# Moving the ring loads of the input image from the SP queue to the ACT queue in the token phase

A Trainium2 kernel in raw Bass, reviewed for correctness before it was run.

## The reference

~~~python
import numpy as np
import jax
import jax.numpy as jnp
def _softmax(x, axis=-1):
    return jax.nn.softmax(x, axis=axis)
def _gelu(x):
    return jax.nn.gelu(x, approximate=True)
def _silu(x):
    return jax.nn.silu(x)
def _sigmoid(x):
    return jax.nn.sigmoid(x)
def _layernorm(x, axis=-1, eps=1e-5):
    m = jnp.mean(x, axis=axis, keepdims=True)
    v = jnp.var(x, axis=axis, keepdims=True)
    return (x - m) / jnp.sqrt(v + eps)
def _scatter_add(tgt, idx, src, axis=0):
    return tgt.at[idx].add(src)
def _segment_sum(src, seg, n):
    return jax.ops.segment_sum(src, seg, n)
kernel_name = 'mk_metaformer_d1_conv_nchw128_570e5f'
def setup_inputs(seed: int = 0):
    np.random.seed(seed)
    _w = jnp.asarray
    def _rec_inputs():
        import jax
        import jax.numpy as jnp
        _gk = jax.random.key(seed)
        x = -3.91e-05 + 0.9999 * jax.random.normal(jax.random.fold_in(_gk, 1), (32, 128, 110, 110), jnp.float32)
        return x
    x = _rec_inputs()
    def _L0_conv_setup():
        import jax, jax.numpy as jnp
        import numpy as np
        C = 128
        H = 110
        K = 768
        NH = 8
        EPS_BN = 1e-05
        EPS_LN = 1e-05
        def make_pos(seq_len, dim):
            pos = np.arange(seq_len, dtype=np.float32)[:, None]
            div = np.exp(np.arange(0, dim, 2, dtype=np.float32) * -(np.log(10000.0) / dim))
            pe = np.zeros((seq_len, dim), dtype=np.float32)
            pe[:, 0::2] = np.sin(pos * div)
            pe[:, 1::2] = np.cos(pos * div)
            return jnp.asarray(pe)
        def _layernorm(t, g, b):
            mu = t.mean(-1, keepdims=True)
            var = t.var(-1, keepdims=True)
            return (t - mu) / jnp.sqrt(var + EPS_LN) * g + b
        key = jax.random.key(seed)
        ks = jax.random.split(key, 10)
        B = 32
        s = 0.05
        return {'x': jax.random.normal(ks[0], (B, C, H, H), jnp.float32), 'conv_w': jax.random.normal(ks[1], (1, C, 7, 7), jnp.float32) * s, 'conv_b': jnp.zeros((1,), jnp.float32), 'bn_g': jnp.ones((1,), jnp.float32), 'bn_b': jnp.zeros((1,), jnp.float32), 'bn_m': jnp.zeros((1,), jnp.float32), 'bn_v': jnp.ones((1,), jnp.float32), 'w_qkv': jax.random.normal(ks[2], (3 * C, C), jnp.float32) * s, 'b_qkv': jnp.zeros((3 * C,), jnp.float32), 'w_o': jax.random.normal(ks[3], (C, C), jnp.float32) * s, 'b_o': jnp.zeros((C,), jnp.float32), 'ln1_g': jnp.ones((C,), jnp.float32), 'ln1_b': jnp.zeros((C,), jnp.float32), 'w1': jax.random.normal(ks[4], (2 * C, C), jnp.float32) * s, 'b1': jnp.zeros((2 * C,), jnp.float32), 'w2': jax.random.normal(ks[5], (C, 2 * C), jnp.float32) * s, 'b2': jnp.zeros((C,), jnp.float32), 'ln2_g': jnp.ones((C,), jnp.float32), 'ln2_b': jnp.zeros((C,), jnp.float32)}
    _L0_conv_all = _L0_conv_setup()
    _L0_conv_in = {k: v for k, v in _L0_conv_all.items() if k in ('conv_w', 'conv_b', 'bn_g', 'bn_b', 'bn_m', 'bn_v', 'w_qkv', 'b_qkv', 'w_o', 'b_o', 'ln1_g', 'ln1_b', 'w1', 'b1', 'w2', 'b2', 'ln2_g', 'ln2_b', )}
    del _L0_conv_all
    def _L0_ffn_setup():
        import jax, jax.numpy as jnp
        import numpy as np
        B, S, D, E, H, O, K = (512, 2048, 128, 64, 512, 128, 8)
        key = jax.random.key(seed)
        k0, k1, k2, k3 = jax.random.split(key, 4)
        x = jax.random.normal(k0, (B, S, D), dtype=jnp.float32)
        gate_w = jax.random.normal(k1, (E, D), dtype=jnp.float32) * (1.0 / np.sqrt(D))
        gate_b = jnp.zeros((E,), dtype=jnp.float32)
        weight1 = jax.random.uniform(k2, (E, D + 1, H), dtype=jnp.float32, minval=-1.0, maxval=1.0) * (1.0 / np.sqrt(D + 1))
        weight2 = jax.random.uniform(k3, (E, H + 1, O), dtype=jnp.float32, minval=-1.0, maxval=1.0) * (1.0 / np.sqrt(H + 1))
        return {'x': x, 'gate_w': gate_w, 'gate_b': gate_b, 'weight1': weight1, 'weight2': weight2}
    _L0_ffn_all = _L0_ffn_setup()
    _L0_ffn_in = {k: v for k, v in _L0_ffn_all.items() if k in ('gate_w', 'gate_b', 'weight1', 'weight2', )}
    del _L0_ffn_all
    return {
        "x": x,
        "L0_conv_conv_w": _L0_conv_in["conv_w"],
        "L0_conv_conv_b": _L0_conv_in["conv_b"],
        "L0_conv_bn_g": _L0_conv_in["bn_g"],
        "L0_conv_bn_b": _L0_conv_in["bn_b"],
        "L0_conv_bn_m": _L0_conv_in["bn_m"],
        "L0_conv_bn_v": _L0_conv_in["bn_v"],
        "L0_conv_w_qkv": _L0_conv_in["w_qkv"],
        "L0_conv_b_qkv": _L0_conv_in["b_qkv"],
        "L0_conv_w_o": _L0_conv_in["w_o"],
        "L0_conv_b_o": _L0_conv_in["b_o"],
        "L0_conv_ln1_g": _L0_conv_in["ln1_g"],
        "L0_conv_ln1_b": _L0_conv_in["ln1_b"],
        "L0_conv_w1": _L0_conv_in["w1"],
        "L0_conv_b1": _L0_conv_in["b1"],
        "L0_conv_w2": _L0_conv_in["w2"],
        "L0_conv_b2": _L0_conv_in["b2"],
        "L0_conv_ln2_g": _L0_conv_in["ln2_g"],
        "L0_conv_ln2_b": _L0_conv_in["ln2_b"],
        "L0_ffn_gate_w": _L0_ffn_in["gate_w"],
        "L0_ffn_gate_b": _L0_ffn_in["gate_b"],
        "L0_ffn_weight1": _L0_ffn_in["weight1"],
        "L0_ffn_weight2": _L0_ffn_in["weight2"],
    }
def reference(x, L0_conv_conv_w, L0_conv_conv_b, L0_conv_bn_g, L0_conv_bn_b, L0_conv_bn_m, L0_conv_bn_v, L0_conv_w_qkv, L0_conv_b_qkv, L0_conv_w_o, L0_conv_b_o, L0_conv_ln1_g, L0_conv_ln1_b, L0_conv_w1, L0_conv_b1, L0_conv_w2, L0_conv_b2, L0_conv_ln2_g, L0_conv_ln2_b, L0_ffn_gate_w, L0_ffn_gate_b, L0_ffn_weight1, L0_ffn_weight2):
    import jax
    import jax.numpy as jnp
    def _L0_conv_ref(x, conv_w, conv_b, bn_g, bn_b, bn_m, bn_v, w_qkv, b_qkv, w_o, b_o, ln1_g, ln1_b, w1, b1, w2, b2, ln2_g, ln2_b):
        import jax, jax.numpy as jnp
        import numpy as np
        C = 128
        H = 110
        K = 768
        NH = 8
        EPS_BN = 1e-05
        EPS_LN = 1e-05
        def make_pos(seq_len, dim):
            pos = np.arange(seq_len, dtype=np.float32)[:, None]
            div = np.exp(np.arange(0, dim, 2, dtype=np.float32) * -(np.log(10000.0) / dim))
            pe = np.zeros((seq_len, dim), dtype=np.float32)
            pe[:, 0::2] = np.sin(pos * div)
            pe[:, 1::2] = np.cos(pos * div)
            return jnp.asarray(pe)
        def _layernorm(t, g, b):
            mu = t.mean(-1, keepdims=True)
            var = t.var(-1, keepdims=True)
            return (t - mu) / jnp.sqrt(var + EPS_LN) * g + b
        B = x.shape[0]
        y = jax.lax.conv_general_dilated(x, conv_w, window_strides=(1, 1), padding=[(15, 15), (15, 15)], rhs_dilation=(5, 5), dimension_numbers=('NCHW', 'OIHW', 'NCHW'))
        y = y + conv_b[None, :, None, None]
        scale = (bn_g / jnp.sqrt(bn_v + EPS_BN))[None, :, None, None]
        y = (y - bn_m[None, :, None, None]) * scale + bn_b[None, :, None, None]
        imp = jax.nn.sigmoid(jax.nn.gelu(y, approximate=False))
        xs = x * imp
        flat = imp[:, 0].reshape(B, -1)
        _, idx = jax.lax.top_k(flat, K)
        idx = jnp.sort(idx, axis=1)
        xf = xs.reshape(B, C, H * H).transpose(0, 2, 1)
        tokens = jnp.take_along_axis(xf, idx[:, :, None], axis=1)
        tokens = tokens + make_pos(H * H, C)[idx]
        qkv = tokens @ w_qkv.T + b_qkv
        q, k_, v = jnp.split(qkv, 3, axis=-1)
        hd = C // NH
        def heads(t):
            return t.reshape(B, K, NH, hd).transpose(0, 2, 1, 3)
        q, k_, v = (heads(q), heads(k_), heads(v))
        scores = jnp.einsum('bhqd,bhkd->bhqk', q, k_) * (1.0 / np.sqrt(hd)).astype(x.dtype)
        attn = jax.nn.softmax(scores, axis=-1)
        o = jnp.einsum('bhqk,bhkd->bhqd', attn, v).transpose(0, 2, 1, 3).reshape(B, K, C)
        o = o @ w_o.T + b_o
        t1 = _layernorm(tokens + o, ln1_g, ln1_b)
        ff = jax.nn.relu(t1 @ w1.T + b1) @ w2.T + b2
        t2 = _layernorm(t1 + ff, ln2_g, ln2_b)
        xf = xf.at[jnp.arange(B)[:, None], idx].set(t2)
        return xf.transpose(0, 2, 1).reshape(B, C, H, H)
    def _L0_ffn_ref(x, gate_w, gate_b, weight1, weight2):
        import jax, jax.numpy as jnp
        import numpy as np
        B, S, D, E, H, O, K = (512, 2048, 128, 64, 512, 128, 8)
        Bn, Sn, Dn = x.shape
        logits = jnp.einsum('bsd,ed->bse', x, gate_w) + gate_b
        probs = jax.nn.softmax(logits, axis=1)
        vals, idx = jax.lax.top_k(probs.transpose(0, 2, 1), K)
        topv = vals.transpose(0, 2, 1)
        topi = idx.transpose(0, 2, 1)
        flat_idx = topi.reshape(Bn, K * E)
        gathered = jnp.take_along_axis(x, flat_idx[:, :, None], axis=1)
        gathered = gathered.reshape(Bn, K, E, Dn)
        pooled = jnp.einsum('bked,bke->bed', gathered, topv)
        ones = jnp.ones((E, Bn, 1), dtype=x.dtype)
        h = jnp.concatenate([pooled.transpose(1, 0, 2), ones], axis=-1)
        h = jax.nn.gelu(jnp.einsum('ebd,edh->ebh', h, weight1), approximate=False)
        h = jnp.concatenate([h, ones], axis=-1)
        out = jnp.einsum('ebh,eho->ebo', h, weight2)
        out = out.transpose(1, 0, 2)
        weighted = jnp.einsum('beo,bke->bkeo', out, topv).reshape(Bn, K * E, O)
        outputs = jnp.zeros((Bn, Sn, O), dtype=x.dtype)
        outputs = outputs.at[jnp.arange(Bn)[:, None], flat_idx].add(weighted)
        return outputs
    def _gn(v, G=32, eps=1e-5):
        B_, C_, H_, W_ = v.shape
        g = v.reshape(B_, G, C_ // G, H_, W_)
        m = jnp.mean(g, axis=(2, 3, 4), keepdims=True)
        s = jnp.var(g, axis=(2, 3, 4), keepdims=True)
        return ((g - m) / jnp.sqrt(s + eps)).reshape(v.shape)
    def _ln_c(v, eps=1e-6):
        m = jnp.mean(v, axis=1, keepdims=True)
        s = jnp.var(v, axis=1, keepdims=True)
        return (v - m) / jnp.sqrt(s + eps)
    def _ln_t(v, eps=1e-5):
        m = jnp.mean(v, axis=-1, keepdims=True)
        s = jnp.var(v, axis=-1, keepdims=True)
        return (v - m) / jnp.sqrt(s + eps)
    def _to_tokens(v):
        B_, C_, H_, W_ = v.shape
        return v.reshape(B_, C_, H_ * W_).transpose(0, 2, 1)
    def _from_tokens(t, like):
        B_, C_, H_, W_ = like.shape
        return t.transpose(0, 2, 1).reshape(B_, C_, H_, W_)
    x = x + _L0_conv_ref(_ln_c(x), L0_conv_conv_w, L0_conv_conv_b, L0_conv_bn_g, L0_conv_bn_b, L0_conv_bn_m, L0_conv_bn_v, L0_conv_w_qkv, L0_conv_b_qkv, L0_conv_w_o, L0_conv_b_o, L0_conv_ln1_g, L0_conv_ln1_b, L0_conv_w1, L0_conv_b1, L0_conv_w2, L0_conv_b2, L0_conv_ln2_g, L0_conv_ln2_b)
    t = _to_tokens(x)
    t = t + _L0_ffn_ref(_ln_t(t), L0_ffn_gate_w, L0_ffn_gate_b, L0_ffn_weight1, L0_ffn_weight2)
    x = _from_tokens(t, x)
    return x
_drawn_inputs = setup_inputs
def setup_inputs(seed=0):
    import zlib
    import numpy as np
    out = dict(_drawn_inputs(seed))
    spreads = {'L0_conv_b_qkv': (0.0, 0.8),
     'L0_conv_b_o': (0.0, 2.0),
     'L0_conv_ln1_g': (1.0, 0.2),
     'L0_conv_ln1_b': (0.0, 0.548),
     'L0_conv_b1': (0.0, 0.8),
     'L0_conv_b2': (0.0, 0.512),
     'L0_conv_ln2_g': (1.0, 0.2),
     'L0_conv_ln2_b': (0.0, 0.567),
     'L0_ffn_gate_b': (0.0, 0.8)}
    factors = {'L0_conv_w_qkv': 5.607,
     'L0_conv_w_o': 4.916,
     'L0_ffn_gate_w': 8.0,
     'L0_ffn_weight1': 8.0,
     'L0_ffn_weight2': 8.0}
    for name, (base, spread) in spreads.items():
        noise = np.random.default_rng([zlib.crc32(name.encode()), seed]).standard_normal(out[name].shape)
        drawn = base * np.exp(spread * noise) if base else spread * noise
        out[name] = jnp.asarray(drawn.astype(out[name].dtype))
    for name, factor in factors.items():
        out[name] = (out[name] * factor).astype(out[name].dtype)
    return out
~~~

## The kernel before

This version passed the check below.

Parts that the change does not touch are left out, as marked.

~~~python
import numpy as np
import concourse.bass as bass
from concourse import mybir
from contextlib import ExitStack
F32 = mybir.dt.float32
BF16 = mybir.dt.bfloat16
U32 = mybir.dt.uint32
ALU = mybir.AluOpType
ACT = mybir.ActivationFunctionType
AX = mybir.AxisListType
C = 128
H = 110
NPIX = H * H
NLOADS = 25
TAPS, DIL, PAD = 7, 5, 15
NTAP = TAPS * TAPS
KTOK = 768
NCH = KTOK // 128
HALF = KTOK // 2
NH, HD = 8, 16
SLOTS = 6
KROWS = SLOTS * HD
E = 64
TOPE = 8
HID = 512
MAPS = NTAP + E
ROWS = NPIX + KTOK
NEG = -1.0e30
FAR = 3.0e7
GROUPS = -(-H // 4)
XRING = 5
SEARCH = 9
GRING = 13
BR = 22
AR = 11
NA = H // AR
DVE_PER, ACT_PER = 800, 20
C_ID, C_ONE, C_LT, C_SH = 0, 128, 256, 384
C_IOTA = C_SH + H + 2 * PAD
C_HROW = C_IOTA + 128
C_W = C_HROW + H
C_TH = C_W + 1
C_S1 = C_TH + 8
C_RAMP = C_S1 + 1
NCONST = C_RAMP + 7
# ... lines 46 to 91 left out
def combine(v, own, mv, bs, bh):
# ... lines 93 to 99 left out
    own.link(v.tensor_tensor(mv[:, :, 1], mv[:, :, 1], bh[:, :], ALU.add))
def hold(eng, sem):
    eng.sem_inc(sem, 1)
def token_phase(nc, B, io, scr, outer):
    ctx = ExitStack()
    with ctx:
        def sb(name, shape, dt=F32):
            return ctx.enter_context(nc.sbuf_tensor(name, shape, dt))
        sem = outer["sem"]
        K = outer["K"]
# ... lines 110 to 115 left out
        WG = sb("WG", [C, MAPS])
# ... lines 117 to 128 left out
        XR = [sb(f"XR{i}", [C, 4 * H]) for i in range(XRING)]
        XT = sb("XT", [H, H, C])
        PG = sb("PG", [H, H, MAPS])
        ST = sb("ST", [H, H, 6])
# ... lines 133 to 150 left out
        RH = RHf.rearrange("p h (j b) -> p h j b", b=6)
# ... lines 152 to 155 left out
        HT = [amem[:, 768 * i:768 * (i + 1)].rearrange("p (a n) -> p a n", a=2) for i in range(2)]
# ... lines 157 to 164 left out
        TT = sb("TT", [C, 2, HALF])
        V = sb("V", [128, NCH, NH, 32])
        omem = sb("omem", [128, KTOK])
        OE = [omem[:, HALF * i:HALF * (i + 1)] for i in range(2)]
        TM = omem[:, :].rearrange("p (c n) -> p c n", c=NCH)
        LS = omem[:, 0:NCH * E].rearrange("p (t e) -> p t e", e=E)
# ... lines 171 to 173 left out
        QS = qmem[:, :].bitcast(BF16).rearrange("p (h n) -> p h n", h=NH)
        KS = kmem[:, :].bitcast(BF16).rearrange("p (h n) -> p h n", h=NH)
        PR = [pmem[:, 768 * i:768 * (i + 1)].rearrange("p (a n) -> p a n", a=2) for i in range(4)]
        F = [omem[:, :], pmem[:, 0:768]]
        QP, KP = [pmem[:, 768 + 1152 * i:1920 + 1152 * i].bitcast(BF16).rearrange("p (a n) -> p a n", a=3)
                  for i in range(2)]
        PD = [outer["psum"][i] for i in range(2)]
        PS = [outer["psum2"][i] for i in range(2)]
        PO = [outer["psum"][2 + i] for i in range(2)]
# ... lines 183 to 192 left out
        act_own, dve_own = sem("act_own"), sem("dve_own")
        x_in = [sem(f"x_in{i}") for i in range(XRING)]
        x_per = [16 * len(range(i, GROUPS, XRING)) for i in range(XRING)]
        y_stored = [sem(f"y_stored{b}") for b in range(5)]
        names = """setup_done filled table_stored rows_ready xt_copied pg_copied maps_scaled conv_ready cnt_ready totals_ready thr_ready
# ... lines 198 to 202 left out
        S = {n: sem(n) for n in names}
        max_in = [sem(f"max_in{i}") for i in range(2)]
        def at(k, per, n):
            return k[0].times(per) + (k[1] * per + n)
        def number(k):
            return k[0].it + k[1]
        def rounds(eng, one):
# ... lines 210 to 220 left out
        def tap_rows(i):
            d = DIL * i - PAD
            return d, max(0, -d), min(H, H - d)
        TAP_ORDER = [3, 0, 1, 2, 4, 5, 6]
        TAP_LIST = [(i, j) for i in TAP_ORDER for j in range(TAPS)]
        MASK_AT, ROOT_AT, EQ_AT, CHOOSE_AT, SEL_AT, RANK_AT, CONV_AT, SPLIT_AT = 3, 1, 5, 14, 17, 20, 5, 22
        IMP_AT, HALF_AT, FACTOR_AT, TURN_MAX_AT = 26, 28, 31, 2
        TAPS_IN_SLOT = 3
        ROWS_IN_MAX = 40
        SEARCH_AT = {3 + 5 * i: i for i in range(SEARCH)}
        LIST_AT = {16 + 5 * i: 2 * i for i in range(NA // 2)}
        ROWS_IN_EXP = 28
        REST = ROWS_IN_MAX + ROWS_IN_EXP
# ... lines 234 to 236 left out
        def _(sp):
            loads = [(K[:, :], io["const"]), (WG[:, 0:NTAP], io["conv_w"]), (WG[:, NTAP:MAPS], io["gateT"]), (Wqkv[:, :], io["wqkvT"]),
                     (Wo[:, :], io["woT"]), (W1[:, :], io["w1T"]),
                     (W2[:, :, :], io["w2T"].rearrange("(b p) c -> p b c", p=128))]
            for n, key in enumerate(("ln1_g", "ln1_b", "ln2_g", "ln2_b")):
                loads.append((brow[:, n, :], io[key].partition_broadcast(128)))
            for n, key in enumerate(("bv", "b_o", "b2")):
                loads.append((bias[32 * n:32 * n + 1, :], io[key].rearrange("(a c) -> a c", a=1)))
            for n, key in enumerate(("bq", "bk", "b1a", "b1b")):
                loads.append((bcol[:, n:n + 1], io[key].rearrange("(p a) -> p a", a=1)))
            for half in range(2):
                loads.append((outer["gb"][half * E:(half + 1) * E, :], io["gate_b"].rearrange("(p a) -> p a", a=1)))
            for n, key in enumerate(("conv_b", "bn_g", "bn_b", "bn_m", "bn_v")):
                loads.append((bnp[:, n:n + 1], io[key].partition_broadcast(128)))
            assert len(loads) == NLOADS
            for dst, src in loads:
                sp.dma_start(dst, src).then_inc(wloaded, 16)
            sp.dma_start(current[NPIX:2 * NPIX, :], io["x"][0, :, :].rearrange("c (q n) -> (c q) n", q=110).rearrange(
                "a n -> (a n)").rearrange("(p c) -> p c", c=C)).then_inc(S["filled"], 16)
            sp.wait_ge(S["filled"], 16)
            def load(k, g):
                before = g - XRING if g >= XRING else GROUPS - 1 - (GROUPS - 1 - g) % XRING - GROUPS
                sp.wait_ge(S["rows_ready"], at(k, GROUPS, GROUPS + before + 1))
                m = min(4, H - 4 * g)
                sp.dma_start(XR[g % XRING][:, 0:m * H],
                             io["x"][bass.ds(number(k), 1), :, 4 * g * H:(4 * g + m) * H].rearrange("a c n -> (a c) n")
                             ).then_inc(x_in[g % XRING], 16)
            def copy_rows(k):
                for b in range(5):
                    sp.wait_ge(y_stored[b], at(k, 16, 16))
                    hold(sp, outer["sp_held"])
                sp.dma_start(table[bass.ds(k[0].times(ROWS) + k[1] * ROWS, NPIX), :].rearrange("(a n) c -> a (n c)", n=10),
                             current[bass.ds((number(k) & 1) * NPIX, NPIX), :].rearrange("(a n) c -> a (n c)", n=10)
                             ).then_inc(S["table_stored"], 16)
            def store_rows(k, b, two_back=None):
                if two_back is not None:
                    sp.wait_ge(S["table_stored"], at(two_back, 16, 16))
                    hold(sp, outer["sp_held"])
                sp.wait_ge(S["y_rows"], at(k, 5, b + 1))
                hold(sp, outer["sp_held"])
                sp.dma_start(current[bass.ds((number(k) & 1) * NPIX + b * BR * H, BR * H), :].rearrange(
                    "(h w) c -> w h c", w=H), XT[:, b * BR:(b + 1) * BR, :]).then_inc(y_stored[b], 16)
            def store_gate(k, b):
                sp.wait_ge(S["g_scaled"], at(k, 5, b + 1))
                hold(sp, outer["sp_held"])
                sp.dma_start(glog[bass.ds(number(k) // 2, 1), b * BR * H:(b + 1) * BR * H, bass.ds(number(k) & 1, 1), :
                                  ].rearrange("o (h w) a e -> w (o h a) e", w=H),
                             PG[:, b * BR:(b + 1) * BR, NTAP:MAPS]).then_inc(S["g_stored"], 16)
            def one(it, kn, kd, kl, ka, kp):
                if kn is not None:
                    for g in range(XRING):
                        load(kn, g)
                if kl is not None:
                    copy_rows(kl)
                if kd is not None:
                    store_rows(kd, 0, ka)
                    for b in range(5):
                        store_gate(kd, b)
                    store_rows(kd, 1)
                    store_rows(kd, 2)
                for g in range(XRING, GROUPS):
                    if kd is not None and g == XRING + 8:
                        store_rows(kd, 3)
                    if kd is not None and g == XRING + 15:
                        store_rows(kd, 4)
                    if kn is not None:
                        load(kn, g)
                if ka is not None:
                    sp.wait_ge(S["x1_ready"], at(ka, 1, 1))
                    hold(sp, outer["sp_held"])
                    sp.dma_start(table[bass.ds(ka[0].times(ROWS) + (ka[1] * ROWS + NPIX), KTOK), :].rearrange("(t p) c -> p t c", p=128),
                                 X1[:, :, :]).then_inc(S["tok_stored"], 16)
                    sp.wait_ge(S["sel_lg_ready"], at(ka, 1, 1))
                    hold(sp, outer["sp_held"])
                    sp.dma_start(glog[bass.ds(number(ka) // 2, 1), NPIX:ROWS, bass.ds(number(ka) & 1, 1), :].rearrange(
                        "o (t p) a e -> p (o t a) e", p=128), LS).then_inc(S["sel_lg_stored"], 16)
            rounds(sp, one)
            for b in range(5):
                sp.wait_ge(y_stored[b], B * 16)
            sp.wait_ge(S["table_stored"], B * 16)
            sp.wait_ge(S["tok_stored"], B * 16)
            sp.wait_ge(S["sel_lg_stored"], B * 16)
            sp.wait_ge(S["g_stored"], B * 80)
        @block.gpsimd
        def _(pool):
            def one(it, kn, kd, kl, ka, kp):
                if kd is not None:
                    pool.wait_ge(S["row_stats"], at(kd, 4, 2))
                    for i in TAP_ORDER:
                        taps = slice(i * TAPS, (i + 1) * TAPS)
                        nc.gpsimd.tensor_tensor(PG[:, :, taps], PG[:, :, taps], bc(r[:, :], [H, H, TAPS], 2), ALU.mult
                                                ).then_inc(S["maps_scaled"], 1)
                if ka is not None:
                    pool.wait_ge(S["tokens_ready"], at(ka, 1, 1))
                    pool.wait_ge(S["tq_ps"], at(ka, 1, 1))
                    if kp is not None:
                        pool.wait_ge(S["tok_stored"], at(kp, 16, 16))
                        pool.wait_ge(S["tt_ready"], at(kp, 3, 3))
                    hold(pool, outer["pool_held"])
                    nc.gpsimd.tensor_copy(X1[:, :, :], X1n[:, :, :]).then_inc(S["carried"], 1)
                    nc.gpsimd.tensor_copy(TK[:, :, :], TKn[:, :, :]).then_inc(S["carried"], 1)
                if kd is not None:
                    pool.wait_ge(S["row_stats"], at(kd, 4, 4))
# ... lines 340 to 343 left out
                if kl is not None:
# ... lines 345 to 347 left out
                    if ka is not None:
                        pool.wait_ge(S["carried"], at(ka, 2, 2))
                    hold(pool, outer["pool_held"])
                    for c in range(NCH):
                        pool.indirect_dma_start(X1n[:, c, :], None, current[:, :],
                                                bass.IndirectOffsetOnAxis(ap=curi[:, c:c + 1], axis=0)
                                                ).then_inc(S["tokens_in"], 16)
                        pool.indirect_dma_start(TKn[:, c, :], None, io["pos"][:, :],
                                                bass.IndirectOffsetOnAxis(ap=pixi[:, c:c + 1], axis=0)
                                                ).then_inc(S["tokens_in"], 16)
                    pool.wait_ge(S["g_stored"], at(kl, 80, 80))
                    hold(pool, outer["pool_held"])
                    for c in range(NCH):
                        pool.indirect_dma_start(glog.rearrange("i n a e -> (i n a) e"),
                                                bass.IndirectOffsetOnAxis(ap=rowi[:, c:c + 1], axis=0),
                                                negt[:, :], None).then_inc(S["masked"], 16)
                    if ka is not None:
                        pool.wait_ge(S["pv_done"], at(ka, 24, 24))
                    for n, parts in enumerate((QP, KP)):
                        pool.wait_ge(S["qk_split"], at(kl, 2, n + 1))
                        hold(pool, outer["pool_held"])
                        pool.dma_start(scr["parts"][n, :, :, :], parts).then_inc(S[f"parts_out{n}"], 16)
                    for n, (dst, order) in enumerate(((QS, (0, 0, 1, 1, 0, 2)), (KS, (0, 1, 0, 1, 2, 0)))):
                        pool.wait_ge(S[f"parts_out{n}"], at(kl, 16, 16))
                        hold(pool, outer["pool_held"])
                        for g, part in enumerate(order):
                            pool.dma_start(dst[g * HD:(g + 1) * HD, :, :],
                                           scr["parts"][n, :, part, :].rearrange("(h d) n -> d h n", d=HD)
                                           ).then_inc(S["heads_in"], 16)
            rounds(pool, one)
            pool.wait_ge(S["masked"], B * NCH * 16)
        @block.scalar
        def _(act):
            a_ = nc.scalar
            act.wait_ge(wloaded, NLOADS * 16)
            act.wait_ge(pool_ready, 1)
            a_.activation(bna[:, 0:1], bnp[:, 4:5], ACT.Sqrt, bias=eps[:, 1:2]).then_inc(bn_root, 1)
            def one(it, kn, kd, kl, ka, kp):
                own = Own(act, act_own, it, ACT_PER)
                def dense(g):
                    n = min(4, H - 4 * g)
                    act.wait_ge(S["rows_ready"], at(kn, GROUPS, GROUPS + g + 1))
                    if kd is not None and (g == 0 or (4 * g + n - 1) // BR > (4 * g - 1) // BR):
                        act.wait_ge(y_stored[(4 * g + n - 1) // BR], at(kd, 16, 16))
                    a_.activation(XT[:, 4 * g:4 * g + n, :], PD[g % 2][0:H, 0:n * C].rearrange("p (a c) -> p a c", a=n),
                                  ACT.Copy).then_inc(S["xt_copied"], 1)
                    a_.activation(PG[:, 4 * g:4 * g + n, :], PO[g % 2][0:H, 0:n * MAPS].rearrange("p (a m) -> p a m", a=n),
                                  ACT.Copy).then_inc(S["pg_copied"], 1)
                def turned(n):
                    act.wait_ge(S["tt_ps"], at(ka, 3, n))
                    if n == 2 and kl is not None:
                        act.wait_ge(S["v_ps"], at(kl, 1, 1))
                    a_.activation(TT[:, :, :], halves(PS[1]), ACT.Copy).then_inc(S["tt_ready"], 1)
                def root(n):
                    act.wait_ge(S["u_var"], at(ka, 3, n))
                    a_.activation(sd[:, :], mv[:, :, 1], ACT.Sqrt, bias=eps[:, 1:2]).then_inc(S["sd3"], 1)
                def spread_rows(first, last):
                    for h in range(first, last):
                        ins = a_.activation(XT[:, h, :], XT[:, h, :], ACT.Identity, bias=Bn[:, h:h + 1], scale=A1[:, h:h + 1])
                        if h % BR == BR - 1:
                            ins.then_inc(S["y_rows"], 1)
                def max_out(half):
                    act.wait_ge(S["max_parts"], at(ka, 4, 2 * half + 2))
                    hold(act, outer["act_held"])
                    for j in range(3):
                        act.dma_start(QS[KROWS + j:KROWS + j + 1, 4 * half:4 * half + 4, :].rearrange(
                            "p h (q n) -> p (h q) n", n=128), m3T[half][:, j, :]).then_inc(max_in[half], 16)
                def heads_out(g):
                    act.wait_ge(S["pv_done"], at(ka, 24, 6 * g + 6))
                    if g >= 2:
                        act.wait_ge(S["oT_ps"], at(ka, 4, g - 1))
                    elif g == 0 and kp is not None:
                        act.wait_ge(S["sel_lg_stored"], at(kp, 16, 16))
                    a_.activation(OE[g % 2], PD[g % 2][:, 0:HALF], ACT.Copy).then_inc(S["o_copied"], 1)
                if kd is not None:
                    act.wait_ge(S["row_stats"], at(kd, 4, 1))
                    a_.activation(t1[:, :], var[:, :], ACT.Sqrt, bias=eps[0:H, 0:1]).then_inc(S["row_roots"], 1)
                    act.wait_ge(S["conv_ready"], at(kd, 1, 1))
                    own.link(a_.activation(t0[:, :], PO[0][0:H, 0:H], ACT.Gelu, bias=bna[0:H, 2:3], scale=bna[0:H, 1:2]))
# ... lines 427 to 450 left out
                if ka is not None:
                    heads_out(3)
                if kn is not None and kd is not None:
                    act.wait_ge(S["g_stored"], at(kd, 80, 80))
                if kn is not None and kl is not None:
                    act.wait_ge(S["aoh_used"], at(kl, NA, NA))
                for g in range(GROUPS):
                    if ka is not None and g == TURN1_AT:
                        turned(1)
# ... lines 460 to 492 left out
                    if kd is not None and REST + 3 * g < H:
                        spread_rows(REST + 3 * g, min(H, REST + 3 * g + 3))
                    if kn is not None:
                        dense(g)
                own.pad()
            rounds(act, one)
        @block.vector
        def _(dve):
# ... lines 501 to 526 left out
            dve.sem_inc(S["setup_done"], 1)
            def one(it, kn, kd, kl, ka, kp):
                own = Own(dve, dve_own, it, DVE_PER, before=DVE_PER)
                link, step = own.link, own.step
                def dense(g):
                    n = min(4, H - 4 * g)
                    dve.wait_ge(S["xt_copied"], at(kn, GROUPS, g + 1))
                    for h in range(4 * g, 4 * g + n):
                        step(v.bn_stats(ST[:, h, :], XT[:, h, :]))
# ... lines 536 to 556 left out
                def root_inverse():
                    dve.wait_ge(S["row_roots"], at(kd, 3, 1))
                    dve.wait_ge(S["pg_copied"], at(kd, GROUPS, GROUPS))
                    v.reciprocal(r[:, :], t1[:, :]).then_inc(S["row_stats"], 1)
                def importance():
# ... lines 562 to 633 left out
                def read_list():
# ... lines 635 to 649 left out
                    step(v.tensor_scalar(base[:, :], base[:, :], float(ROWS), None, ALU.add))
                    link(v.tensor_copy(lists[:, bass.ds(kl[0].times(6) + kl[1] * 6, 6)], pix[:, :]))
                    v.tensor_scalar(gstep[:, :], gstep[:, :], -1.0, 2.0 * ROWS, ALU.mult, ALU.add).then_inc(S["rows_known"], 1)
                def max_parts(half):
# ... lines 654 to 750 left out
                if ka is not None:
                    heads_out(2)
                    heads_out(3)
                for g in range(GROUPS):
                    if kl is not None and g == 0:
                        tokens()
# ... lines 757 to 777 left out
                    if ka is not None and g == W2_AT + 7:
                        norm(None, 3)
                        dve.sem_inc(S["u_ready"], 1)
                    if kn is not None:
                        dense(g)
                if kn is not None:
                    variance()
                own.pad()
            rounds(dve, one)
        @block.tensor
        def _(pe):
            t = nc.tensor
            pe.sem_inc(S["rows_ready"], GROUPS)
            pe.wait_ge(wloaded, NLOADS * 16)
            t.matmul(PO[0][:, 0:MAPS], K[:, C_ONE:C_ONE + 128], WG[:, :], start=True, stop=True).then_inc(wsummed, 1)
            pe.wait_ge(S["setup_done"], 1)
            def one(it, kn, kd, kl, ka, kp):
                def dense(g):
                    pe.wait_ge(x_in[g % XRING], at(kn, x_per[g % XRING], 16 * (g // XRING + 1)))
                    if g >= 2:
                        pe.wait_ge(S["xt_copied"], at(kn, GROUPS, g - 1))
                        pe.wait_ge(S["pg_copied"], at(kn, GROUPS, g - 1))
                    for j in range(min(4, H - 4 * g)):
                        xs = XR[g % XRING][:, j * H:(j + 1) * H]
                        t.transpose(PD[g % 2][0:H, j * C:(j + 1) * C], xs, ident)
                        ins = t.matmul(PO[g % 2][0:H, j * MAPS:(j + 1) * MAPS], xs, WGc[:, :], start=True, stop=True)
                    ins.then_inc(S["rows_ready"], 1)
                def conv(first, last):
                    for n in range(first, min(last, NTAP)):
                        i, j = TAP_LIST[n]
                        d, lo, hi = tap_rows(i)
# ... lines 809 to 851 left out
                def turn_max(half):
                    pe.wait_ge(S["max_parts"], at(ka, 4, 2 * half + 1))
                    hold(pe, outer["pe_held"])
                    for j in range(3):
                        ins = t.transpose(PO[1][0:24, :].bitcast(BF16)[:, 128 * j:128 * j + 128],
# ... lines 857 to 872 left out
                if kd is not None:
                    pe.wait_ge(S["xt_copied"], at(kd, GROUPS, GROUPS))
                    pe.wait_ge(S["pg_copied"], at(kd, GROUPS, GROUPS))
                if ka is not None:
                    pe.wait_ge(S["heads_in"], at(ka, 2 * SLOTS * 16, 2 * SLOTS * 16))
# ... lines 878 to 927 left out
                if ka is not None:
                    weigh(23)
                    turn_heads(3)
                if kn is not None and kd is not None:
                    pe.wait_ge(S["thr_ready"], at(kd, 1, 1))
                if kn is not None and kl is not None:
                    pe.wait_ge(S["rows_known"], at(kl, 1, 1))
                for g in range(GROUPS):
                    if ka is not None and g == TURN1_AT:
                        pe.wait_ge(S["o_ready"], at(ka, 4, 4))
# ... lines 938 to 979 left out
                    if ka is not None and g == LG_AT:
# ... lines 981 to 984 left out
                        ins.then_inc(S["sel_lg_ps"], 1)
                    if kn is not None:
                        dense(g)
            rounds(pe, one)
def pick_phase(nc, B, io, scr, outer):
    ctx = ExitStack()
    with ctx:
        def sb(name, shape, dt=F32):
            return ctx.enter_context(nc.sbuf_tensor(name, shape, dt))
# ... lines 994 to 997 left out
        L = two("L", [128, ROWS])
        GR = [sb(f"GR{i}", [128, 4, 2 * E]) for i in range(GRING)]
# ... lines 1000 to 1005 left out
        XN = sb("XN", [128, TOPE, C])
# ... lines 1007 to 1015 left out
        S = {n: sem("pick_" + n) for n in """turned l_filled max_ready exp_done idx_ready var_ready sd_ready
            scale_ready scaled summed""".split()}
        at = lambda k, per, n: k * per + n
        PER = 60
        PAIRS = B // 2
        TILES = [(row, 128) for row in range(0, NPIX - 511, 512)]
        TILES += [(512 * len(TILES), (NPIX - 512 * len(TILES)) // 4), (NPIX, 128), (NPIX + 512, (KTOK - 512) // 4)]
        NTL = len(TILES)
# ... lines 1024 to 1026 left out
        def _(sp):
            with sp.Fori(0, PAIRS) as i:
                for t, (row, m) in enumerate(TILES):
                    sp.wait_ge(S["turned"], at(i, NTL, t + 1))
                    sp.dma_start(GR[t % GRING][0:m, :, :], scr["glog"][bass.ds(i, 1), row:row + 4 * m, :, :].rearrange(
                        "o (p r) a e -> (o p) r (a e)", r=4)).then_inc(g_in[t % GRING], 16)
        @block.gpsimd
        def _(pool):
            def gather(j, u, first):
                i = j * 2 + u
                pool.wait_ge(S["idx_ready"], at(i, 1, 1))
                if not first:
                    pool.wait_ge(kept[u], at(j, 16, 0))
                    pool.wait_ge(S["scaled"], at(i, 1, -1))
                hold(pool, outer["pool_held"])
                for n in range(TOPE):
                    pool.indirect_dma_start(XG[u][:, n, :], None, scr["table"][:, :],
                                            bass.IndirectOffsetOnAxis(ap=ri[u][:, n:n + 1], axis=0)
                                            ).then_inc(rows_in[u], 16)
                pool.wait_ge(rows_in[u], at(j, 16 * TOPE, 16 * TOPE))
                hold(pool, outer["pool_held"])
                pool.dma_start(scr["picked"][bass.ds(i * 128, 128), :], XG[u][:, :, :].rearrange("p k c -> p (k c)")
                               ).then_inc(kept[u], 16)
            for u in range(2):
# ... lines 1051 to 1057 left out
        def _(act):
# ... lines 1059 to 1075 left out
            def back(i, u):
# ... lines 1077 to 1082 left out
                act.wait_ge(S["summed"], at(i, 1, 1))
                a_.activation(PT[:, bass.ds(i * 128, 128)], ps[u][:, 0:128], ACT.Copy)
            fill(0, 0, True)
            fill(1, 1, True)
# ... lines 1087 to 1103 left out
        def _(dve):
# ... lines 1105 to 1109 left out
            def maxima(own, j, u, i):
                dve.wait_ge(S["l_filled"], at(i, NTL, NTL + len(pt)))
                hold(dve, outer["dve_held"])
                own.link(v.max(mval[u][:, :], L[u][:, :]))
                v.tensor_scalar(nmax[u][:, :], mval[u][:, 0:1], -1.0, None, ALU.mult).then_inc(S["max_ready"], 1)
            def places(own, i, u):
# ... lines 1116 to 1119 left out
                step(v.tensor_scalar(pbase[:, :], pbase[:, :], 2.0 * ROWS, None, ALU.add))
                step(v.tensor_copy(rows[:, bass.ds(i * TOPE, TOPE)], rf[:, :]))
                v.tensor_copy(ri[u][:, :], rf[:, :]).then_inc(S["idx_ready"], 1)
            def moments(own, j, u):
# ... lines 1124 to 1127 left out
                link(v.tensor_scalar(pv8[u][:, :], pv8[u][:, :], rz[:, 0:1], None, ALU.mult))
                step(v.tensor_copy(topv[:, bass.ds(i * TOPE, TOPE)], pv8[u][:, :]))
                dve.wait_ge(rows_in[u], at(j, 16 * TOPE, 16 * TOPE))
                for n in range(TOPE):
# ... lines 1132 to 1162 left out
        def _(pe):
            t_ = nc.tensor
            pe.sem_inc(S["turned"], GRING)
            def turn(j, u):
                i = j * 2 + u
                for t, (row, m) in enumerate(TILES):
                    pe.wait_ge(g_in[t % GRING], at(i, 32, 16 * (t // GRING + 1)))
                    pe.wait_ge(S["l_filled"], at(i, NTL, t + 1))
                    hold(pe, outer["pe_held"])
                    out = pt[(t + NTL * u) % len(pt)][:, 0:4 * m].rearrange("c (p r) -> c r p", r=4)
                    for r in range(4):
# ... lines 1174 to 1193 left out
def expert_phase(nc, B, io, scr, outer):
    ctx = ExitStack()
    with ctx:
        def sb(name, shape, dt=F32):
            return ctx.enter_context(nc.sbuf_tensor(name, shape, dt))
        sem = outer["sem"]
        K, PT = outer["K"], outer["PT"]
        NW, NG, NC = 4, E // 4, HID // 128
# ... lines 1202 to 1206 left out
        PTE = sb("PTE", [C, E, B])
        HB = [sb(f"HB{i}", [128, 4, NC, B]) for i in range(2)]
        HG = [sb(f"HG{i}", [128, 4, NC, B]) for i in range(2)]
        OS = [sb(f"OS{i}", [128, C]) for i in range(2)]
# ... lines 1211 to 1214 left out
        S = {n: sem("ex_" + n) for n in "b1_in b2_in b1_turned b1_ready picked h_ps h_biased h_ready o_ps o_ready stored0 stored1".split()}
        block = ctx.enter_context(nc.Block())
        @block.sync
        def _(sp):
            for g in range(NG):
                if g >= NW:
                    sp.wait_ge(S["o_ps"], g - NW + 1)
                sp.dma_start(W1S[g % NW][:, :, :], io["weight1"][4 * g:4 * g + 4, 0:C, :].rearrange("e d n -> d e n")
                             ).then_inc(w1_in[g % NW], 16)
                for c in range(NC):
                    sp.dma_start(W2S[g % NW][:, :, c, :], io["weight2"][4 * g:4 * g + 4, c * 128:(c + 1) * 128, :].rearrange(
                        "e p n -> p e n")).then_inc(w2_in[g % NW], 16)
        @block.gpsimd
        def _(pool):
            for j in range(4):
                pool.dma_start(B2[32 * j:32 * j + B, :, :], io["weight2"][:, HID, :].rearrange("(g j) c -> j g c", j=4)[j, :, :]
                               .partition_broadcast(B)).then_inc(S["b2_in"], 16)
            for g in range(NG):
# ... lines 1233 to 1267 left out
        def _(act):
            act.dma_start(B1[:, :], io["weight1"][:, C, :]).then_inc(S["b1_in"], 16)
            for g in range(NG):
                act.wait_ge(S["h_biased"], g + 1)
# ... lines 1272 to 1308 left out
def finish_phase(nc, B, io, scr, outer):
    ctx = ExitStack()
    with ctx:
        def sb(name, shape, dt=F32):
            return ctx.enter_context(nc.sbuf_tensor(name, shape, dt))
# ... lines 1314 to 1316 left out
        OE = sb("sOE", [128, C])
        XG = sb("sXG", [128, TOPE, C])
        WK = sb("WK", [128, TOPE, C])
        DG = sb("DG", [128, TOPE, 128])
        IR = sb("IR", [128, TOPE, 128])
        EQ = sb("EQ", [128, TOPE, TOPE, 128])
        EL = sb("EL", [128, TOPE, 128])
# ... lines 1324 to 1328 left out
        S = {n: sem("sc_" + n) for n in """loaded diag_ready spread_ps eq_ready sums_ps rows_ready scattered
            tokens_in tokens_out tokens_done turned copied0 copied1 copied2""".split()}
        at = lambda k, per, n: k * per + n
        PER = 60
        PAIRS = B // 2
# ... lines 1334 to 1336 left out
        NT, PX = 11, 10
        TWO = 2 * NT
        RING = 7
        FT = [sb(f"FT{i}", [H, PX, C]) for i in range(RING)]
        OT = [sb(f"OT{i}", [C, H, PX]) for i in range(RING)]
        PARTS = [(0, 4), (4, 4), (8, 2)]
        NP = len(PARTS)
        ps = [outer["psum"][i] for i in range(NP)]
        f_in = outer["tile_in"]
        PICKED_IN = PAIRS * 32
        f_out = [sem(f"f_out{i}") for i in range(RING)]
        USES = [len(range(i, TWO, RING)) for i in range(RING)]
        OPERANDS_AT, EQ_AT, EL_AT, SUM_AT, ADD_AT = 6, 7, 11, 12, 20
        AHEAD = 2
# ... lines 1351 to 1356 left out
        def _(sp):
            with sp.Fori(0, PAIRS) as k:
                sp.wait_ge(S["tokens_out"], at(k, 2 * NCH * 16, 2 * NCH * 16))
                hold(sp, outer["sp_held"])
                sp.wait_ge(S["scattered"], at(k, 16 * TOPE, 16 * TOPE))
                hold(sp, outer["sp_held"])
                for n in range(TWO):
                    s, tile = n // NT, n % NT
                    before = n - RING if n >= RING else RING * (USES[n] - 1) + n - TWO
                    sp.wait_ge(S["turned"], at(k, NP * TWO, NP * (TWO + before + 1)))
                    sp.dma_start(FT[n % RING][:, :, :], table[bass.ds(k * 2 * ROWS + s * ROWS + tile * H * PX, H * PX), :
                                                              ].rearrange("(p a) c -> p a c", a=PX)).then_inc(f_in[n % RING], 16)
        @block.gpsimd
        def _(pool):
            pool.sem_inc(S["tokens_done"], 1)
            def picked(k):
                pool.dma_start(OE[:, :], scr["expert_out"][bass.ds(k * 2, 2), :, :].rearrange("a e c -> (a e) c")
                               ).then_inc(S["loaded"], 16)
                pool.dma_start(XG[:, :, :].rearrange("p k c -> p (k c)"), scr["picked"][bass.ds(k * 128, 128), :]
                               ).then_inc(S["loaded"], 16)
            def one(i, more):
                pool.wait_ge(S["rows_ready"], at(i, 1, 1))
                hold(pool, outer["pool_held"])
                for n in range(TOPE):
                    pool.indirect_dma_start(table[:, :], bass.IndirectOffsetOnAxis(ap=ri[:, n:n + 1], axis=0),
                                            XG[:, n, :], None, bounds_check=B * ROWS - 1, oob_is_err=False
                                            ).then_inc(S["scattered"], 16)
# ... lines 1384 to 1532 left out
def build(nc, B, io, scr):
    with ExitStack() as ctx:
        outer = {
            "sem": lambda name: ctx.enter_context(nc.semaphore(name)),
            "K": ctx.enter_context(nc.sbuf_tensor("K", [128, NCONST], F32)),
            "lists": ctx.enter_context(nc.sbuf_tensor("lists", [128, B * NCH], U32)),
            "gb": ctx.enter_context(nc.sbuf_tensor("gb", [128, 1], F32)),
            "psum2": [ctx.enter_context(nc.psum_tensor(f"pair{i}", [128, 2, 512], F32)) for i in range(2)],
            "psum": [ctx.enter_context(nc.psum_tensor(f"bank{i}", [128, 512], F32)) for i in range(4)],
# ... lines 1542 to 1548 left out
        for name in ("topv", "rows"):
            outer[name] = ctx.enter_context(nc.sbuf_tensor(name, [128, B // 2 * TOPE], F32))
        outer["PT"] = ctx.enter_context(nc.sbuf_tensor("PT", [C, B * E], F32))
# ... lines 1552 to 1554 left out
def kernel(**inputs):
# ... lines 1556 to 1560 left out
    B = x.shape[0]
# ... lines 1562 to 1574 left out
    io = {n: nc.dram_tensor("in_" + n, a.shape, F32, kind="ExternalInput").ap() for n, a in arrays.items()}
    io["out"] = nc.dram_tensor("out", (B, C, NPIX), F32, kind="ExternalOutput").ap()
    scr = {
        "parts": nc.dram_tensor("parts", (2, C, 3, KTOK), BF16, kind="Internal").ap(),
        "current": nc.dram_tensor("current", (2 * NPIX, C), F32, kind="Internal").ap(),
        "table": nc.dram_tensor("table", (B * ROWS, C), F32, kind="Internal").ap(),
        "glog": nc.dram_tensor("glog", (B // 2, ROWS, 2, E), F32, kind="Internal").ap(),
        "picked": nc.dram_tensor("picked", (B // 2 * 128, TOPE * C), F32, kind="Internal").ap(),
        "expert_out": nc.dram_tensor("expert_out", (B, E, C), F32, kind="Internal").ap(),
# ... lines 1584 to 1588 left out
~~~

## The change

The token phase streams each image through a ring of five SBUF buffers, `XR`. SP still fills the first five groups of an image. ACT now issues every later group from inside its `dense(g)`, right after it learns that PE has finished with the slot. SP then has no loads between its row stores, so `store_rows(kd, 3)` and `store_rows(kd, 4)` follow the first three directly.

~~~diff
--- before.py
+++ after.py
@@ -293,15 +293,10 @@
                     for b in range(5):
                         store_gate(kd, b)
                     store_rows(kd, 1)
                     store_rows(kd, 2)
-                for g in range(XRING, GROUPS):
-                    if kd is not None and g == XRING + 8:
-                        store_rows(kd, 3)
-                    if kd is not None and g == XRING + 15:
-                        store_rows(kd, 4)
-                    if kn is not None:
-                        load(kn, g)
+                    store_rows(kd, 3)
+                    store_rows(kd, 4)
                 if ka is not None:
                     sp.wait_ge(S["x1_ready"], at(ka, 1, 1))
                     hold(sp, outer["sp_held"])
                     sp.dma_start(table[bass.ds(ka[0].times(ROWS) + (ka[1] * ROWS + NPIX), KTOK), :].rearrange("(t p) c -> p t c", p=128),
@@ -386,8 +381,14 @@
                 own = Own(act, act_own, it, ACT_PER)
                 def dense(g):
                     n = min(4, H - 4 * g)
                     act.wait_ge(S["rows_ready"], at(kn, GROUPS, GROUPS + g + 1))
+                    if g + XRING < GROUPS:
+                        hold(act, outer["act_held"])
+                        m = min(4, H - 4 * (g + XRING))
+                        act.dma_start(XR[g % XRING][:, 0:m * H],
+                                      io["x"][bass.ds(number(kn), 1), :, 4 * (g + XRING) * H:(4 * (g + XRING) + m) * H].rearrange(
+                                          "a c n -> (a c) n")).then_inc(x_in[g % XRING], 16)
                     if kd is not None and (g == 0 or (4 * g + n - 1) // BR > (4 * g - 1) // BR):
                         act.wait_ge(y_stored[(4 * g + n - 1) // BR], at(kd, 16, 16))
                     a_.activation(XT[:, 4 * g:4 * g + n, :], PD[g % 2][0:H, 0:n * C].rearrange("p (a c) -> p a c", a=n),
                                   ACT.Copy).then_inc(S["xt_copied"], 1)
~~~

## The check

The check is the build for the chip, then a run in the instruction-level simulator with its race detector on. The run must end, and the outputs must be finite and agree with the reference within bounds. The ways it can end:

A. it passes
B. a data race: two accesses to the same memory (SBUF, PSUM or DRAM) that nothing orders, a PSUM bank conflict among them
C. a semaphore race: a wait that different increments can meet, or an increment or clear that is not ordered with a wait and can change what the wait sees
D. deadlock or hang: instructions wait on each other for ever, whether the build finds the cycle, the simulator stops, or the run times out
E. NaN or inf turns up in an output or on the way
F. wrong values: finite, but they differ from the reference by more than the check allows
G. a read of memory that was never written or still holds another tile's data, or an access out of bounds
H. the build refuses the kernel: no space, an operand or instruction that the hardware rules do not allow, or a check of the builder such as low-precision accumulation
I. the chip stops the program with an error

## The review, before the run

**Ring slot reuse (highest risk).** ACT's `dense(g)` waits for `rows_ready` at `GROUPS + g + 1`. PE's last matmul of group g raises that count, on top of the initial `pe.sem_inc(S["rows_ready"], GROUPS)`. Only PE reads `XR`, and its matmuls complete in program order (the Trainium skill, TensorE page). Slot g % 5 is therefore free when ACT loads group g + 5 into it, and (g + 5) % 5 = g % 5.

**Coverage.** `GROUPS` is 28. The guard `g + XRING < GROUPS` admits g = 0..22, so ACT loads groups 5..27 and SP loads 0..4. Nothing is loaded twice or left out. Group 27 has m = 110 - 108 = 2 rows, and PE reads two.

**`x_in`, now raised from two queues.** Slot 0 serves groups 0, 5, 10, 15, 20, 25: one SP increment and five from ACT, 96 in all, equal to `x_per[0]`. Slots 1 and 2 also get 96, slots 3 and 4 get 80.

Two increments of one semaphore must not be in flight together where a wait asks for only one of them.
- ACT issues g + 5 only after `rows_ready` for g, and PE reached that only after its wait on `x_in` for g.
- SP's next-image load into slot 0 has before = -3 and waits for 28k + 26, which is the previous image's group 25. That follows PE's wait for ACT's last load into the slot.

Each slot therefore has one load in flight at a time. Each wait has one set of increments that can meet it, and the writes from both queues are ordered through PE.

**Deadlock.** PE `dense(g)` already waits for `xt_copied` and `pg_copied` at g - 1, which means ACT has finished `dense(g-2)`. The new need is that ACT has issued the load in `dense(g-5)`, an earlier point in ACT's stream. No new cycle arises there.

On SP, `store_rows(kd, 3)` needs row 87, which ACT spreads at g = 6 (68 + 18 .. 88). `store_rows(kd, 4)` needs row 109, spread at g = 13. On the way ACT waits for `y_stored[1]` at g = 5 and `y_stored[2]` at g = 11, both already stored by SP. It waits for blocks 3 and 4 at g = 16 and g = 22, after the rows those stores need. No later load of the same trip sits behind these SP waits any more.

**Earlier stores of blocks 3 and 4.** They read `XT` behind `y_rows`, and ACT overwrites `XT` behind `y_stored`. The half of `current` they write is cleared by block 0's `table_stored` wait, earlier in SP's order. None of this relied on the `rows_ready` waits that left SP. The `x1_ready` and `sel_lg_ready` stores have their own waits.

**ACT stream.** The `rows_ready` wait now precedes the hold and the DMA instead of the activation, but ACT's stream is in order, so the PSUM reads of `PD` and `PO` remain behind it. The y-block wait still stands before the `XT` write. `own` counts are unchanged, because the added instructions do not go through `own`.

**`act_held`.** It gains 23 per image, under 1000 in the phase with `max_out`'s two. No visible code waits on it, and `dve_own` already runs to 800 per image.

**Prologue and epilogue.** With `kn` None neither queue loads. With `kd` None the stores stay skipped, since the new lines are inside the `kd` branch. PE waits for every load, so none survives the phase.

**Build.** `act.dma_start` is already used in `max_out`. `number(kn)` comes from the same `rounds` helper that SP uses. The access pattern and dtype are those of SP's `load`, a plain fp32 copy that the ACT queue may issue (the Trainium skill, DMA page).

**Numerics.** The same bytes reach the same slots.

Least trust: the `x_in` semaphores fed by two queues, and the loop-register address on ACT, whose helper code is not shown.

Chances: A 89, B 3, C 3, D 2, E 0.3, F 0.7, G 0.5, H 1.3, I 0.2.

Forecast: A.

## The result

The version failed with a semaphore race.

~~~text
SemaphoreRace: SP (I-202) waits for semaphore $136 table_stored >= 16, which can be met by SP (I-149) (incremented it to 16) and also by SP (I-200) (incremented it to 32): on hardware the wait may pass after either.
~~~

## The repair

A later version passed the same check. Against the failing version:

~~~diff
--- before.py
+++ after.py
@@ -255,47 +255,47 @@
                 "a n -> (a n)").rearrange("(p c) -> p c", c=C)).then_inc(S["filled"], 16)
             sp.wait_ge(S["filled"], 16)
             def load(k, g):
                 before = g - XRING if g >= XRING else GROUPS - 1 - (GROUPS - 1 - g) % XRING - GROUPS
                 sp.wait_ge(S["rows_ready"], at(k, GROUPS, GROUPS + before + 1))
                 m = min(4, H - 4 * g)
                 sp.dma_start(XR[g % XRING][:, 0:m * H],
                              io["x"][bass.ds(number(k), 1), :, 4 * g * H:(4 * g + m) * H].rearrange("a c n -> (a c) n")
                              ).then_inc(x_in[g % XRING], 16)
-            def copy_rows(k):
+            def copy_rows(k, one_back):
+                if one_back is not None:
+                    sp.wait_ge(S["table_stored"], at(one_back, 16, 16))
+                    hold(sp, outer["sp_held"])
                 for b in range(5):
                     sp.wait_ge(y_stored[b], at(k, 16, 16))
                     hold(sp, outer["sp_held"])
                 sp.dma_start(table[bass.ds(k[0].times(ROWS) + k[1] * ROWS, NPIX), :].rearrange("(a n) c -> a (n c)", n=10),
                              current[bass.ds((number(k) & 1) * NPIX, NPIX), :].rearrange("(a n) c -> a (n c)", n=10)
                              ).then_inc(S["table_stored"], 16)
-            def store_rows(k, b, two_back=None):
-                if two_back is not None:
-                    sp.wait_ge(S["table_stored"], at(two_back, 16, 16))
-                    hold(sp, outer["sp_held"])
+            def store_rows(k, b):
                 sp.wait_ge(S["y_rows"], at(k, 5, b + 1))
                 hold(sp, outer["sp_held"])
                 sp.dma_start(current[bass.ds((number(k) & 1) * NPIX + b * BR * H, BR * H), :].rearrange(
                     "(h w) c -> w h c", w=H), XT[:, b * BR:(b + 1) * BR, :]).then_inc(y_stored[b], 16)
             def store_gate(k, b):
                 sp.wait_ge(S["g_scaled"], at(k, 5, b + 1))
                 hold(sp, outer["sp_held"])
                 sp.dma_start(glog[bass.ds(number(k) // 2, 1), b * BR * H:(b + 1) * BR * H, bass.ds(number(k) & 1, 1), :
                                   ].rearrange("o (h w) a e -> w (o h a) e", w=H),
                              PG[:, b * BR:(b + 1) * BR, NTAP:MAPS]).then_inc(S["g_stored"], 16)
             def one(it, kn, kd, kl, ka, kp):
                 if kn is not None:
                     for g in range(XRING):
                         load(kn, g)
                 if kl is not None:
-                    copy_rows(kl)
+                    copy_rows(kl, ka)
                 if kd is not None:
-                    store_rows(kd, 0, ka)
+                    store_rows(kd, 0)
                     for b in range(5):
                         store_gate(kd, b)
                     store_rows(kd, 1)
                     store_rows(kd, 2)
                     store_rows(kd, 3)
                     store_rows(kd, 4)
                 if ka is not None:
                     sp.wait_ge(S["x1_ready"], at(ka, 1, 1))
                     hold(sp, outer["sp_held"])
~~~

## Which parts matter

Each of these was run through the same check:

- the repair without its part at lines 271 to 274 (from `def store_rows(k, b, two_back=None):`) of the failing version: passed the check

## Why

**The fault.** In each full trip, SP's `one` calls `copy_rows(kl)` and then `store_rows(kd, 0, ka)`. The copy raises `table_stored` by 16. The store begins with `sp.wait_ge(S["table_stored"], at(two_back, 16, 16))`, which asks for the copy of image `ka`, one image older than `kl`. A newer copy on the same semaphore has therefore already been issued when SP waits for the older one.

With the first images the numbers are those of the message. Image 0's copy (I-149) takes the count to 16. One trip later image 1's copy (I-200) takes it to 32. Then `store_rows(kd, 0, ka)` with `ka` = image 0 waits for 16 (I-202). If copy 0 is not known to be complete before copy 1 is issued, increments of either copy can meet that wait.

**Why the change exposed it.** The two lines stand unchanged in the version that passed. What went is `load(kn, g)` for g = 5..27, which SP issued after `copy_rows(kl)` in the same trip. PE waited for those loads on `x_in` and raised `rows_ready`. SP's first loads of the next trip, ahead of the next copy, wait for `rows_ready` up to the last group. SP thus learned that DMAs queued behind copy 0 had landed.

The likely account of why that counted as order is as follows. The Trainium skill's DMA page says that each engine's semaphore increment lands after that engine's earlier writes, and that a transfer uses the largest k up to 16 dividing the slowest dimensions.
- The copy has 1210 rows, so k = 11 as written. Both of its sides are contiguous, and if software merges the rows into one run and splits that run, as the page says it can for a contiguous pattern, k = 16.
- An `XR` load has 128 partitions, so k = 16 and it covers every engine the copy can use.
- The `y_stored` stores, which `copy_rows` does wait for, have 110 partitions, so k = 11. They leave five engines of the copy unobserved if it runs on 16, and none if it runs on the same eleven, so the account needs the copy to be split wider than its 1210 rows give.

After the change, no observed SP load lies between copy 0 and copy 1. ACT's loads go through another queue, whose order against SP's is not fixed.

**The repair.** `copy_rows(kl, ka)` now starts with `sp.wait_ge(S["table_stored"], at(one_back, 16, 16))`, before the new copy is issued. Only the older copy can meet that wait, so at most one copy is in flight on the semaphore.

This cures the race. SP executes `copy_rows` before `store_rows(kd, 0)`, so the half of `current` that image `kd` overwrites is still protected by a real wait for image `ka`'s copy. When `ka` is None there is no earlier copy to wait for.

The matching call `copy_rows(kl, ka)` is needed to pass the argument. Taking the old wait out of `store_rows` is tidying: the repair without its part at lines 271 to 274 passed. If the call stayed `store_rows(kd, 0)` in that run, the restored wait was never executed. In that case a live second wait was not run; it would already be satisfied. The new wait without its `hold` is also not run.

**Not settled.** The detector's model of DMA order is not shown, nor how the copy is split over engines, so the account by engine counts is an inference; it fits both results if the copy runs on more than the eleven engines of the `y_stored` stores. Left-out lines could hold another link. No run restores only SP's loads.

## On a chip

It can do harm if the copy uses engines that the `y_stored` stores do not; on the same eleven engines, the increments of those stores would land after the older copy's writes. By the skill's DMA page, named above, two DMAs in flight on one semaphore can fill a count together, so the wait can pass while part of the older copy is still reading `current`, and `store_rows` would then overwrite it and put wrong rows in `table`. The older copy has most of a trip to finish, so this would probably be rare; no chip run is shown.

## The review in hindsight

The review missed the fault and gave C a chance of 3. The step that failed is: "The half of `current` they write is cleared by block 0's `table_stored` wait, earlier in SP's order. None of this relied on the `rows_ready` waits that left SP." It took the wait to mean that image `ka`'s copy had landed, without counting which increments could be outstanding.

The count was available in the printed code. `copy_rows(kl)` comes just before `store_rows(kd, 0, ka)`, and both use `S["table_stored"]`. The wait is for 16 while issued copies can already bring 32. No visible line waits for the older copy before the newer one is issued. With that seen, the next question was what had ordered the two copies until then, and the loads being moved off SP were the obvious candidate.

The review did apply the right test for waits that ask for one DMA at a time, "Two increments of one semaphore must not be in flight together", but only to `x_in`, the semaphore whose increments the diff moves. Its account of `x_in` agrees with the outcome: no message concerns it, and the repair leaves ACT's loads as they were. The `rows_ready` waits were judged for the memory they protect, and not for the DMA completions that SP learned through them.

## What to carry to other kernels

When DMAs or waits move from one queue to another, recheck every semaphore that the old queue still raises, including those the diff does not touch: the moved work may have been what showed that earlier DMAs had landed. For each wait, count the increments already issued when it runs; if a newer DMA on the same semaphore is among them, an older target does not by itself identify the older DMA. Wait for the previous DMA before issuing the next one on that semaphore, as the repair does, or give each in-flight slot its own.
